# A change to a kernel

A Trainium2 kernel in raw Bass. Each change is traced through the code before it is run; then its result is given, and at the end why.

## The kernel

This version passes the check below. Parts that the changes do not touch are left out, as marked.

~~~python
from contextlib import ExitStack
import concourse.bass as bass
from concourse import mybir
F32 = mybir.dt.float32
F32R = mybir.dt.float32r
I32 = mybir.dt.int32
U32 = mybir.dt.uint32
ALU = mybir.AluOpType
ACT = mybir.ActivationFunctionType
AX_X = mybir.AxisListType.X
P = 128
HID = 256
# ... lines 13 to 16 left out
NG = TOK // TG
TPG = TG // P
# ... lines 19 to 36 left out
    then(dve.tensor_tensor(tied, tied, earlier.unsqueeze(1).broadcast_to(shape), ALU.mult))
    then(dve.tensor_tensor(above, above, tied, ALU.add))
    then(dve.tensor_reduce(both, above, AX_X, ALU.add))
    then(dve.tensor_scalar(first[:, 0], both, 0.5, None, ALU.is_lt))
    then(dve.tensor_scalar(both, both, 1.5, None, ALU.is_lt))
    return dve.tensor_tensor(first[:, 1], both, first[:, 0], ALU.subtract)
def mamba_phase(nc, xres, ident, raw, banks, scratch, tiny, xT, next_loads, keys, split, x, w_xz, w_bc, w_dt, conv_w, conv_b, dt_bias, a_log, d_param, norm_w,
                w_out):
    xT_hi, xT_lo = xT
    ctx_T, wk, ctx_loaded, k_ready = keys
    wq_raw, wq_loaded, wq_copied, wq_split = split
    NCT = w_xz.shape[1]
    HD = 64
    HPT = P // HD
    NH = NCT * HPT
    CB = 2
    SEQ = 256
    BG = TG // SEQ
    TAPS = conv_w.shape[-1]
    CONV = TAPS - 1
    EPS = 1e-5
    N = NG * NCT
    XZ = 2 * KK * P
# ... lines 60 to 66 stand in the diff
        def sb(name, shape, dt=F32):
            return ctx.enter_context(nc.sbuf_tensor("m_" + name, shape, dt))
        def sem(name):
            s = ctx.enter_context(nc.semaphore("m_" + name))
            numbers.append(s.num)
            return s
        a_dram = nc.dram_tensor("a_by_head", [NG, NH, TG], F32, kind="Internal").ap()
        w_dram = nc.dram_tensor("w_split", [NCT, P, 4 * KK * P], F32, kind="Internal").ap()
        neg_half = tiny[:, 0:NT]
        d_ch = tiny[:, NT:NT + NCT]
        cb = tiny[:, NT + NCT:NT + NCT + conv_b.shape[1]]
        cw = sb("cw", [P, conv_w.shape[1], TAPS])
        won = sb("won", [P, NCT, HID])
        ones = sb("ones", [P, 1])
        cb_diag = sb("cb_diag", [P, 2 * BG, 2 * P])
        cb_off = sb("cb_off", [P, 2 * BG, P])
        dt = sb("dt", [P, 2 * TPG, NH])
        cum = sb("cum", [P, 2 * TPG, NH])
        wbc_hi = sb("wbc_hi", [P, KK, CB * P], F32R)
        wbc_lo = sb("wbc_lo", [P, KK, CB * P], F32R)
        wdt_hl = sb("wdt_hl", [P, KK, 2, NH], F32R)
        fold = sb("fold", [P, NH])
        dtb = sb("dtb", [P, NH])
        neg_a = sb("neg_a", [P, NH])
        nw = sb("nw", [P, NCT])
# ... lines 92 to 98 left out
        a_all = [sb(f"a_all{u}", [P, HPT, TG])[:] for u in range(3)]
        mat = sb("mat", [P, 3, 3 * HPT * BG * P])
# ... lines 101 to 113 left out
        dtT = late[:, CB * TG:(CB + 1) * TG]
        aT = late[:, (CB + 1) * TG:(CB + 1) * TG + SEQ]
        t_u = late[:, (CB + 1) * TG + SEQ:(CB + 2) * TG].rearrange("p (t h) -> p t h", t=TPG)
        flat = scratch.rearrange("p t c -> p (t c)")
        bcT = flat[:, 0:CB * TG].rearrange("p (i t) -> p i t", i=CB)
        xn = flat[:, CB * TG:3 * CB * TG].rearrange("p (n c) -> p n c", n=EARLY)
        bps = flat[:, 2 * CB * TG:3 * CB * TG].rearrange("p (i t) -> p i t", i=CB)
        thz = flat[:, 6 * TG:7 * TG]
        t_z = flat[:, 7 * TG:7 * TG + SEQ].rearrange("p (t h) -> p t h", t=TPG)
        wdt = flat[:, 7 * TG + SEQ:7 * TG + SEQ + KK * NH].rearrange("p (k h) -> p k h", k=KK)
        def pb(name, banks=1):
            return ctx.enter_context(nc.psum_tensor("m_" + name, [P, banks * TG], F32))
        shared = [banks[:, b * TG:(b + 1) * TG] for b in range(4)]
        ps_x, ps_z, ps_t = shared[0:2], shared[2], shared[3]
        ps_y, ps_s = pb("ps_y"), pb("ps_s")
        ps_out = pb("ps_out", 2)
        x_loaded = [sem(f"x_loaded{g}") for g in range(NG)]
        wdt_loaded, wbc_loaded, small_loaded, late_loaded = (
            sem(n) for n in ("wdt_loaded", "wbc_loaded", "small_loaded", "late_loaded"))
        wo_loaded = [sem(f"wo_loaded{i}") for i in range(2)]
        raw_loaded = [sem(f"raw_loaded{u}") for u in range(RING)]
        w_stored = [sem(f"w_stored{u}") for u in range(3)]
        w_hi_act, w_hi_pool, w_lo_done, a_stored = (
# ... lines 137 to 144 stand in the diff
            sem(n) for n in ("dtT_ready", "dtT_done", "dt_ready", "dt_step", "dt_exp", "a_exp", "a_neg", "dA_done"))
        cum_ready, cum_done, aT_ready, aT_done = (
            sem(n) for n in ("cum_ready", "cum_done", "aT_ready", "aT_done"))
        halved, bc_ready, bc_scaled, bc_copied, bc_conv, bc_tanh, bc_done = (
            sem(n) for n in ("halved", "bc_ready", "bc_scaled", "bc_copied", "bc_conv", "bc_tanh", "bc_done"))
        cb_ready, cb_done = sem("cb_ready"), sem("cb_done")
        (x_ready, z_ready, t_ready, y_ready, out_ready, sum_ready) = (
            sem(n) for n in ("x_ready", "z_ready", "t_ready", "y_ready", "out_ready", "sum_ready"))
        (x_scaled, gap_done, exp_done, x_tanh, z_tanh, g_squared) = (
            sem(n) for n in ("x_scaled", "gap_done", "exp_done", "x_tanh", "z_tanh", "g_squared"))
        mat_off = sem("mat_off")
        (conv_step, x_silu, z_silu, xdt_done, mat_done, gy_done, g_done, sum_mean, x_added) = (
            sem(n) for n in ("conv_step", "x_silu", "z_silu", "xdt_done", "mat_done", "gy_done", "g_done",
                             "sum_mean", "x_added"))
        (g_summed, r_veps, r_done) = (sem(n) for n in ("g_summed", "r_veps", "r_done"))
        w_loaded, a_loaded = ([sem(f"{n}{u}") for u in range(3)] for n in ("w_loaded", "a_loaded"))
        def batches(ap):
            return ap.rearrange("p (b t) -> p b t", b=BG)
        def tile_bank(n):
            if n >= EARLY:
                return ps_s[:, n % 2 * HID:(n % 2 + 1) * HID]
            return (ps_out[:, 0:HID], ps_out[:, TG:TG + HID], ps_t[:, 0:HID], ps_x[1][:, 0:HID])[n % 4]
        def tile_whole(n):
# ... lines 168 to 176 left out
        def kept(h):
            return slice(h % 2 * TPG, (h % 2 + 1) * TPG)
        def xn_slot(n):
            return n if n < EARLY else n % TPG
        def diagonal(u):
            return mat[:, u, 0:2 * HPT * BG * P].rearrange("p (h c) -> p h c", h=HPT)
        def beside(u):
            return mat[:, u, 2 * HPT * BG * P:].rearrange("p (h c) -> p h c", h=HPT)
        def first_rows(u, h, b):
            at = (h * BG + b) * 2 * P
            pair = mat[:, u, at:].rearrange("p (j t) -> p j t", t=P)
            step = (2 * HPT * BG * P + (h * BG + b) * P - at) // P
            return pair[:, 0:step + 1:step, :]
        def later_rows(u, h, b):
            at = (h * BG + b) * 2 * P + P
            return mat[:, u, at:at + P]
        block = ctx.enter_context(nc.Block())
        @block.sync
        def _(sp):
            x_t = x.rearrange("b (n p) c -> p (b n) c", p=P)
            def x_load(g):
                ts = slice(g * TPG, (g + 1) * TPG)
                sp.dma_start(xres[:, ts, :], x_t[:, ts, :]).then_inc(x_loaded[g], 16)
# ... lines 200 to 206 stand in the diff
                sp.dma_start(w_dram[c], wxz[c % 3].rearrange("p s w k m -> p (s w k m)").bitcast(F32))\
                    .then_inc(w_stored[c % 3], 16)
                if c + RING < NCT:
                    raw_load(c + RING)
            def w_load(n):
                sp.wait_ge(z_ready, n - 2)
                if n == NCT:
                    for u in range(3):
                        sp.wait_ge(w_stored[u], 16 * ((NCT - u + 2) // 3))
                sp.dma_start(wxz[n % 3].rearrange("p s w k m -> p (s w k m)").bitcast(F32), w_dram[n % NCT])\
                    .then_inc(w_loaded[n % 3], 16)
            def a_store(h):
                sp.wait_ge(aT_done, h + 1)
                for i in range(2):
                    sp.dma_start(a_dram[h].rearrange("h (r i t) -> i h r t", i=2, t=P)[i],
                                 aT[i * NH:(i + 1) * NH, :].rearrange("h (r t) -> h r t", t=P))\
                        .then_inc(a_stored, 16)
            def a_load(n):
                g, c, u = n // NCT, n % NCT, n % 3
                if n >= 3:
                    sp.wait_ge(gap_done, HPT * (n - 2))
                if c == 0:
                    sp.wait_ge(a_stored, 32 * (g + 1))
                row = a_dram[g, c * HPT:(c + 1) * HPT, :].rearrange("h t -> (h t)")
                sp.dma_start(a_all[u].rearrange("p h t -> p (h t)"), row.partition_broadcast(P))\
                    .then_inc(a_loaded[u], 16)
            x_load(0)
            x_load(1)
            sp.dma_start(wdt[:], w_dt).then_inc(wdt_loaded, 16)
            sp.dma_start(wbc[:], w_bc).then_inc(wbc_loaded, 16)
            for dst, src in ((cw[:], conv_w), (cb[:], conv_b), (dtb[:], dt_bias.partition_broadcast(P)),
                             (neg_a[:], a_log.partition_broadcast(P))):
                sp.dma_start(dst, src).then_inc(small_loaded, 16)
            for c in range(RING):
                raw_load(c)
            wo_load(0)
# ... lines 243 to 255 stand in the diff
                if k + 5 < N:
                    a_load(k + 5)
                if AHEAD <= k + 4 < NCT:
                    w_store(k + 4)
                elif NCT <= k + 4 < N:
                    w_load(k + 4)
                if j == 24 and 0 <= g < NG - 1:
                    a_store(g + 1)
                if k == (NG - 1) * NCT + 2:
                    sp.wait_ge(w_lo_done, NCT)
                    sp.wait_ge(a_stored, 32 * NG)
                    sp.wait_ge(cb_done, BG * NG)
                    for dst, src, loaded in next_loads:
                        sp.dma_start(dst, src).then_inc(loaded, 16)
        @block.gpsimd
        def _(pool):
            def consts():
                pool.memset(neg_half[:], -0.5).then_inc(consts_done, 1)
                pool.memset(ones[:], 1.0).then_inc(consts_done, 1)
                pool.memset(upto[:], 1.0).then_inc(consts_done, 1)
                pool.memset(neg_after[:], -1.0).then_inc(consts_done, 1)
                pool.memset(mask[:], 1.0).then_inc(consts_done, 1)
                pool.tensor_tensor(fold[:], ident[:, 0:NH], ident[:, NH:P], ALU.add).then_inc(fold_done, 1)
# ... lines 279 to 284 left out
            def ln_root(g):
                ts = slice(g * TPG, (g + 1) * TPG)
                pool.wait_ge(ln_aggr, g + 1)
                pool.tensor_scalar(rstd[:, ts], mv[:, ts, 1], EPS, 0.0, ALU.add, ALU.add).then_inc(ln_veps, 1)
                pool.wait_ge(ln_veps, g + 1)
                pool.tensor_tensor(rstd[:, ts], rstd[:, ts], neg_half[:, ts], ALU.pow).then_inc(ln_rstd, 1)
            def normalise(n):
                pool.wait_ge(ln_rstd, n // TPG + 1)
                pool.wait_ge(xT_ready, n - TPG - (TPG if n < EARLY + TPG else 0) + 1)
                pool.tensor_scalar(xn[:, xn_slot(n), :], xres[:, n, :], mv[:, n, 0:1], rstd[:, n:n + 1],
                                   ALU.subtract, ALU.mult).then_inc(normed_late, 1)
            def small_low():
                pool.wait_ge(small_hi, 2)
                pool.tensor_tensor(wdt_hl[:, :, 1, :], wdt[:], wdt_hl[:, :, 0, :].bitcast(F32), ALU.subtract)\
                    .then_inc(small_lo, 1)
                pool.tensor_tensor(wbc_lo[:], wbc[:], wbc_hi[:].bitcast(F32), ALU.subtract).then_inc(small_lo, 1)
            def part(c, s):
                return wxz[c % 3][:, s].rearrange("p w k m -> p (w k m)")
            def w_high(c):
                pool.wait_ge(raw_loaded[c % RING], 16 * (c // RING + 1))
                pool.wait_ge(z_ready, c - 2)
                pool.wait_ge(w_stored[c % 3], 16 * (c // 3))
                pool.tensor_copy(part(c, 0), w_raw[:, c % RING]).then_inc(w_hi_pool, 1)
            def w_low(c):
                if c < AHEAD:
                    pool.wait_ge(w_hi_act, c + 1)
                else:
# ... lines 312 to 322 stand in the diff
                pool.wait_ge(cb_done, (n // NCT + 1) * BG)
                pool.tensor_tensor(off, off, cb_off[:, g * BG:(g + 1) * BG, :].rearrange("p b t -> p (b t)").unsqueeze(1)
                                   .broadcast_to([P, HPT, BG * P]), ALU.mult).then_inc(mat_off, 1)
            def product(n):
                pool.wait_ge(gy_done, n + 1)
                pool.wait_ge(z_silu, n + 1)
                if n >= 2:
                    pool.wait_ge(out_ready, n - 1)
                    pool.wait_ge(g_squared, n - 1)
                pool.tensor_tensor(gT[:, n % 2, :], gy[:, n % 2, :], zs[:, n % 2, :], ALU.mult).then_inc(g_done, 1)
            def add_square(n):
                g, c = n // NCT, n % NCT
                pool.wait_ge(g_squared, n + 1)
                if c == 0:
                    if g >= 2:
                        pool.wait_ge(sum_ready, g - 1)
                    pool.tensor_copy(g_sum[:, g % 2, :], g_sq[:, n % 2, :]).then_inc(g_summed, 1)
                else:
                    pool.wait_ge(g_summed, n)
                    pool.tensor_tensor(g_sum[:, g % 2, :], g_sum[:, g % 2, :], g_sq[:, n % 2, :], ALU.add)\
                        .then_inc(g_summed, 1)
            def root(g):
                pool.wait_ge(sum_mean, g + 1)
                pool.tensor_scalar(r_out[:], r_out[:], 4 * EPS, 0.0, ALU.add, ALU.add).then_inc(r_veps, 1)
                pool.wait_ge(r_veps, g + 1)
                pool.tensor_tensor(r_out[:], r_out[:], neg_half[:, 0:TPG], ALU.pow).then_inc(r_done, 1)
            consts()
            ln_root(0)
            ln_root(1)
            small_low()
            for c in range(AHEAD):
                w_low(c)
            w_high(AHEAD)
            w_low(AHEAD)
            matrices_off(0)
            for n in range(N):
                g, j = n // NCT, n % NCT
                if j == 1 and n > 1:
                    root(g - 1)
                if n + 1 < N:
                    pool.wait_ge(mat_done, n + 2)
# ... lines 364 to 380 stand in the diff
                    if 7 <= j < 7 + TPG:
                        normalise((g + 2) * TPG + j - 7)
            root(NG - 1)
        @block.scalar
        def _(act):
            def xT_high(n):
                act.wait_ge(xT_ready, tile_whole(n))
                act.activation(xT_hi[:, :, n * P:(n + 1) * P], tile_bank(n).rearrange("p (k t) -> p k t", k=KK),
                               ACT.Copy).then_inc(xT_hi_done, 1)
            def dtT_copy(h):
                act.wait_ge(dtT_ready, h + 1)
                if h >= 1:
                    act.wait_ge(dt_ready, h)
                act.activation(dtT[:], ps_s[:, :], ACT.Copy).then_inc(dtT_done, 1)
            def soft_exp(h):
                act.wait_ge(dt_step, SOFT * h + 2)
                act.activation(t_u[:], t_u[:], ACT.Exp).then_inc(dt_exp, 1)
            def aT_copy(h):
                act.wait_ge(aT_ready, h + 1)
                if h >= 1:
                    act.wait_ge(a_stored, 32 * h)
                act.activation(aT[:], ps_s[:, 0:SEQ], ACT.Copy).then_inc(aT_done, 1)
            def bc_scale(h, i):
                m = h * CB + i
                act.wait_ge(bc_ready, m + 1)
                if h >= 1:
                    act.wait_ge(bc_done, m - CB + 1)
                act.activation(bxc[:, i, :], bc_bank(h, i), ACT.Identity, bias=cb[:, NCT + i:NCT + i + 1],
                               scale=cw[:, NCT + i, TAPS - 1:TAPS]).then_inc(bc_scaled, 1)
            def bc_copy(h, i):
                act.activation(bps[:, i, :], bc_bank(h, i), ACT.Copy).then_inc(bc_copied, 1)
            def bc_tanh_of(h, i):
                act.wait_ge(bc_conv, (h * CB + i + 1) * CONV)
                act.activation(bc_taps(h, i), bxc[:, i, :], ACT.Tanh).then_inc(bc_tanh, 1)
            def w_high(c):
                act.wait_ge(raw_loaded[c % RING], 16)
# ... lines 417 to 423 stand in the diff
                if n >= 2:
                    act.wait_ge(x_silu, n - 1)
                act.activation(xc[:, n % 2, :], ps_x[n % 2][:, :], ACT.Identity, bias=cb[:, c:c + 1],
                               scale=cw[:, c, TAPS - 1:TAPS]).then_inc(x_scaled, 1)
            def gaps(n, h):
                g, c, u = n // NCT, n % NCT, n % 3
                if h == 0:
                    act.wait_ge(a_loaded[u], 16 * (n // 3 + 1))
                    if c == 0:
                        act.wait_ge(cum_done, g + 1)
                    if n >= 3:
                        act.wait_ge(y_ready, n - 2)
                head = c * HPT + h
                for b in range(BG):
                    t = g % 2 * TPG + 2 * b
                    act.activation(first_rows(u, h, b),
                                   a_all[u][:, h, b * SEQ:(b + 1) * SEQ].rearrange("p (j t) -> p j t", t=P),
                                   ACT.Relu, bias=cum[:, t, head:head + 1], scale=-1.0)
                    last = act.activation(later_rows(u, h, b), a_all[u][:, h, b * SEQ + P:(b + 1) * SEQ],
                                          ACT.Relu, bias=cum[:, t + 1, head:head + 1], scale=-1.0)
                last.then_inc(gap_done, 1)
            def decays(n):
                act.wait_ge(gap_done, HPT * (n + 1))
                act.activation(mat[:, n % 3], mat[:, n % 3], ACT.Exp, scale=-1.0).then_inc(exp_done, 1)
# ... lines 448 to 455 left out
            def tanh_z(n):
# ... lines 457 to 459 left out
                act.activation(thz, ps_z[:, :], ACT.Tanh, scale=0.5).then_inc(z_tanh, 1)
            def wq_high():
                act.wait_ge(wq_loaded, 16)
                act.wait_ge(z_ready, N)
                for k in range(KK):
                    act.activation(xT_hi[:, k, :], wq_raw[:, k, :], ACT.Copy).then_inc(wq_copied, 1)
            def prepare_next(n):
                h, j = n // NCT + 1, n % NCT
                if j == 3:
                    bc_scale(h, 0)
                if j == 4:
                    bc_copy(h, 0)
                if j == 6:
                    bc_scale(h, 1)
                if j == 7:
                    bc_copy(h, 1)
                if j == 8:
                    bc_tanh_of(h, 0)
                if j == 9:
                    dtT_copy(h)
                if j == 11:
                    bc_tanh_of(h, 1)
                if j == 13:
                    soft_exp(h)
                if j in (14, 28) and h + 1 < NG:
                    for n in range(2):
                        xT_high((h + 1) * TPG + n + (2 if j == 28 else 0))
                if j == 24:
                    aT_copy(h)
            act.wait_ge(wdt_loaded, 16)
# ... lines 490 to 499 stand in the diff
            act.wait_ge(small_lo, 2)
            bc_scale(0, 0)
            soft_exp(0)
            w_high(1)
            bc_scale(0, 1)
            for n in range(TPG, EARLY):
                xT_high(n)
            w_high(2)
# ... lines 508 to 523 stand in the diff
            tanh_x(0)
            decays(0)
            tanh_z(0)
            scale_x(1)
            gaps(1, 0)
            gaps(1, 1)
            tanh_x(1)
            decays(1)
            tanh_z(1)
# ... lines 533 to 538 stand in the diff
                if n + 2 < N:
                    gaps(n + 2, 0)
                if n + 2 < N:
                    gaps(n + 2, 1)
                if n + 1 < N:
                    tanh_x(n + 1)
                if n == N - 1:
                    wq_high()
                if n >= 1:
                    square(n - 1)
                if n + 1 < N:
                    tanh_z(n + 1)
                if n < N - NCT:
                    prepare_next(n)
                if n + 2 < N:
                    decays(n + 2)
            square(N - 1)
        @block.vector
        def _(dve):
            def tile_stats(n):
                if n % TPG == 0:
                    dve.wait_ge(x_loaded[n // TPG], 16)
                dve.bn_stats(st[:, n, :], xres[:, n, :]).then_inc(ln_stats, 1)
            def tile_aggr(g):
# ... lines 563 to 570 left out
            def xT_low(n):
                dve.wait_ge(xT_hi_done, tile_whole(n))
                ts = slice(n * P, (n + 1) * P)
# ... lines 574 to 607 left out
            def bc_taps_of(h, i, k):
# ... lines 609 to 611 left out
                elif k == 1:
# ... lines 613 to 641 left out
            def matrices(n):
# ... lines 643 to 646 left out
                dve.tensor_tensor(diag, diag, cb_diag[:, g * BG:(g + 1) * BG, :].rearrange("p b t -> p (b t)").unsqueeze(1)
                                  .broadcast_to([P, HPT, BG * 2 * P]), ALU.mult).then_inc(mat_done, 1)
# ... lines 649 to 658 left out
            def x_times_dt(n):
                g, c = n // NCT, n % NCT
                dve.wait_ge(t_ready, n + 1)
                dve.tensor_tensor(xdt[:].rearrange("p t (h d) -> p t h d", h=HPT),
                                  ps_t[:, :].rearrange("p (t h d) -> p t h d", t=TPG, h=HPT),
                                  dt[:, kept(g), c * HPT:(c + 1) * HPT].unsqueeze(3)
                                  .broadcast_to([P, TPG, HPT, HD]), ALU.mult).then_inc(xdt_done, 1)
            def gate(n):
                c = n % NCT
                dve.wait_ge(y_ready, n + 1)
                if n == 0:
                    dve.wait_ge(late_loaded, 16 * (1 + HPT))
# ... lines 671 to 685 left out
            def prepare_next(n):
                h, j = n // NCT + 1, n % NCT
                if h + 1 < NG:
                    if j < TPG:
                        tile_stats((h + 1) * TPG + j)
                    if j == 4:
                        tile_aggr(h + 1)
                    if j in (15, 16, 29, 30):
                        xT_low((h + 1) * TPG + {15: 0, 16: 1, 29: 2, 30: 3}[j])
                if 5 <= j < 5 + CONV:
                    bc_taps_of(h, 0, j - 4)
                if 8 <= j < 8 + CONV:
                    bc_taps_of(h, 1, j - 7)
                if j == 11:
                    bc_silu(h, 0)
                if j == 12:
                    soft_begin(h)
                if j == 13:
                    bc_silu(h, 1)
                if j == 14:
                    soft_first(h)
                    soft_step(LOG1P[-2])
                if 15 <= j < 19:
                    for c in LOG1P[-3 - 2 * (j - 15):-5 - 2 * (j - 15):-1]:
                        soft_step(c)
                if j == 19:
                    soft_end(h)
                if j == 20:
                    masked(h, 0)
                if j == 22:
                    cum_copy(h)
                if j == 26:
                    masked(h, 1)
# ... lines 719 to 745 left out
            xT_low(5)
            cum_copy(0)
            for k in range(1, TAPS):
                bc_taps_of(0, 0, k)
            xT_low(6)
            xT_low(7)
            for k in range(1, TAPS):
                bc_taps_of(0, 1, k)
            bc_silu(0, 0)
            bc_silu(0, 1)
            conv_x(0)
            masked(0, 0)
            masked(0, 1)
            silu_x(0)
            matrices(0)
            silu_z(0)
            for n in range(N):
                turned = n % NCT == 1 and n > 1
                if n >= 1:
                    gate(n - 1)
                if turned:
                    mean_out(n // NCT - 1)
                x_times_dt(n)
                if n + 1 < N:
# ... lines 770 to 781 stand in the diff
                dve.tensor_tensor(xT_lo[:, k, cols], wq_raw[:, k, cols], xT_hi[:, k, cols].bitcast(F32), ALU.subtract)\
                    .then_inc(wq_split, 1)
            wq_low(0, 0)
            gate(N - 1)
            wq_low(0, 1)
            wq_low(1, 0)
            wq_low(1, 1)
            mean_out(NG - 1)
            add_out(NG - 1)
        @block.tensor
        def _(pe):
            def turn(n):
                if n < EARLY:
                    pe.wait_ge(normed, n + 1)
                    xn_n, ps = xn[:, n, :], tile_bank(n)
                    if n >= 4:
                        pe.wait_ge(xT_lo_done, n - 3)
                else:
                    pe.wait_ge(normed_late, n - EARLY + 1)
                    xn_n, ps = xn[:, xn_slot(n), :], tile_bank(n)
                for k in range(KK):
                    last = pe.transpose(ps[:, k * P:(k + 1) * P], xn_n[:, k * P:(k + 1) * P], ident)
                last.then_inc(xT_ready, 1)
            def dt_proj(h):
                pe.wait_ge(xT_lo_done, (h + 1) * TPG)
                if h == 0:
                    pe.wait_ge(small_lo, 1)
                else:
                    pe.wait_ge(bc_copied, h * CB)
                ts = slice(h * TG, (h + 1) * TG)
# ... lines 812 to 841 left out
            def bc(h, i):
                if h == 0:
                    pe.wait_ge(small_lo, 2)
                elif i == 0:
# ... lines 846 to 852 left out
                ts, cols = slice(h * TG, (h + 1) * TG), slice(i * P, (i + 1) * P)
# ... lines 854 to 858 left out
            def c_times_b(h, b):
# ... lines 860 to 865 left out
                elif h == 0:
                    pe.wait_ge(aT_done, 1)
                elif h + 1 < NG:
# ... lines 869 to 877 left out
            def project(n, which, ps, ready):
                ts, u = slice(n // NCT * TG, (n // NCT + 1) * TG), n % 3
# ... lines 880 to 884 left out
            def x_proj(n):
# ... lines 886 to 891 left out
                elif n == 1:
# ... lines 893 to 901 left out
                pe.wait_ge(x_silu, n + 1)
                if n >= 1:
                    pe.wait_ge(xdt_done, n)
                else:
                    pe.wait_ge(xT_lo_done, EARLY)
                for q in range(TPG):
                    last = pe.transpose(ps_t[:, q * P:(q + 1) * P], xs[:, n % 2, q * P:(q + 1) * P], ident)
                last.then_inc(t_ready, 1)
            def scan(n):
                u = n % 3
                pe.wait_ge(xdt_done, n + 1)
                pe.wait_ge(mat_done, n + 1)
                pe.wait_ge(mat_off, n + 1)
                if n >= 1:
                    pe.wait_ge(gy_done, n)
                for b in range(BG):
                    for half, at in ((0, 0), (1, P)):
                        for h in range(HPT):
                            last = pe.matmul(ps_y[h * HD:(h + 1) * HD, b * SEQ + at:(b + 1) * SEQ],
                                             xdt[:, 2 * b + half, h * HD:(h + 1) * HD],
                                             later_rows(u, h, b) if half else first_rows(u, h, b),
                                             start=half == 0, stop=half == 1, skip_group_check=True)
                last.then_inc(y_ready, 1)
# ... lines 925 to 934 stand in the diff
                    last = pe.matmul(ps_out[:, q * HID:(q + 1) * HID], gT[:, n % 2, q * P:(q + 1) * P],
                                     won[:, c, :], start=c == 0 and q % 2 == 0, stop=c == NCT - 1,
                                     skip_group_check=True)
                last.then_inc(out_ready, 1)
            def sums(g):
                pe.wait_ge(g_summed, (g + 1) * NCT)
                if g < NG - 2:
                    pe.wait_ge(xT_lo_done, (g + 3) * TPG)
                elif g < NG - 1:
                    pe.wait_ge(cb_done, (g + 2) * BG)
                for q in range(TPG):
                    last = pe.matmul(ps_s[:, q:q + 1], g_sum[:, g % 2, q * P:(q + 1) * P], ones[:],
                                     start=True, stop=True)
                last.then_inc(sum_ready, 1)
            def context_keys(p):
                if p == 0:
                    pe.wait_ge(ctx_loaded, 16 * 4)
                if p < 2:
                    pe.wait_ge(x_silu, N - 1 + p)
                elif p == 2:
                    pe.wait_ge(z_silu, N)
                else:
                    pe.wait_ge(xdt_done, N)
# ... lines 958 to 961 left out
            def prepare_next(n):
                h, j = n // NCT + 1, n % NCT
                if j == 2:
                    bc(h, 0)
                if j == 5:
                    bc(h, 1)
                if j == 8:
                    dt_proj(h)
                if j == 10:
                    dt_fold(h)
                if j == 13 and h + 1 < NG:
                    pe.wait_ge(dt_step, SOFT * h + 1)
                    turn((h + 1) * TPG)
                    turn((h + 1) * TPG + 1)
                if j == 17:
                    c_times_b(h, 0)
                if j == 21:
                    sum_dA(h)
                if j == 23:
                    turn_sums(h)
                if j == 25:
                    c_times_b(h, 1)
                if j == 27 and h + 1 < NG:
                    pe.wait_ge(cb_done, h * BG + 2)
                    turn((h + 1) * TPG + 2)
                    turn((h + 1) * TPG + 3)
# ... lines 988 to 1002 left out
            for n in range(N):
                transposes(n)
                if n + 2 < N:
                    x_proj(n + 2)
                if n + 1 < N:
                    z_proj(n + 1)
                if n < N - NCT:
                    prepare_next(n)
                if n == N - 1:
                    context_keys(0)
                turned = n % NCT == 1 and n > 1 or n == N - 1
# ... lines 1014 to 1021 left out
            out_proj(N - 1)
# ... lines 1023 to 1030 left out
def cross_attention_phase(nc, xres, ident, raw, banks, xn_ffn, logits, routes, wr_parts, wq_parts, x2_loaded, k_ready, wq_split, retired, next_weights,
# ... lines 1032 to 1048 left out
    with ExitStack() as ctx:
        def sb(name, shape, dt=F32):
            return ctx.enter_context(nc.sbuf_tensor("a_" + name, shape, dt))
        def sem(name):
            return ctx.enter_context(nc.semaphore("a_" + name))
# ... lines 1054 to 1107 left out
        bias_loaded, rows_loaded, wo_loaded = sem("bias_loaded"), sem("rows_loaded"), sem("wo_loaded")
# ... lines 1109 to 1140 left out
        def _(sp):
# ... lines 1142 to 1148 left out
            sp.dma_start(raw[:, 0:NH * HID], wo).then_inc(wo_loaded, 16)
# ... lines 1150 to 1164 left out
        def _(pool):
# ... lines 1166 to 1175 left out
            def ln_root(b):
                ts = slice(b * TB, (b + 1) * TB)
# ... lines 1178 to 1207 left out
        def _(act):
            def xT_high(b):
                act.wait_ge(xT_ready, b + 1)
                act.activation(xT_hi[:, b % 2].rearrange("p k (q t) -> p q k t", q=TB),
                               ps_m[:, :].rearrange("p (q k t) -> p q k t", q=TB, k=KK), ACT.Copy)\
                    .then_inc(xT_hi_done, 1)
# ... lines 1214 to 1226 left out
            def sT_copy(b, i):
# ... lines 1228 to 1230 left out
                act.activation(sT[:, i, :], unit_bank(b, i)[:, :], ACT.Copy).then_inc(sT_done, 1)
            def ss_copy(b):
# ... lines 1233 to 1235 left out
                act.activation(ss[:], ps_m[:, 0:TT], ACT.Copy).then_inc(ss_copied, 1)
            def vw_low(p, n):
# ... lines 1238 to 1241 left out
                for e in range(2):
                    last = act.activation(vw[0:SE, (2 * p + e) % RING, n, :], bank[0:SE, e * HID:(e + 1) * HID], ACT.Copy)
# ... lines 1244 to 1247 left out
            def pT_copy(b, q):
                act.wait_ge(pT_ready, b * TB + q + 1)
                act.activation(pT[:].rearrange("p n t -> p (n t)"), ps_t[:, :], ACT.Copy).then_inc(pT_done, 1)
# ... lines 1251 to 1258 left out
            xT_high(0)
# ... lines 1260 to 1265 left out
            for p in range(NP):
                act.wait_ge(kT_ready, p + 1)
                act.activation(kT[:, :, p * P:(p + 1) * P], ps_k[p].rearrange("p (v t) -> p v t", v=NKV), ACT.Copy)\
# ... lines 1269 to 1272 left out
            xT_high(1)
            for i in range(NU):
                sT_copy(0, i)
            def f_high(b):
# ... lines 1277 to 1279 left out
                elif b >= 1:
                    act.wait_ge(logits_ready, b)
                    act.wait_ge(x2_stored, 32 * b)
                act.activation(x2_parts(b)[0].rearrange("p k (q t) -> p q k t", q=TB),
                               ps_m[:, :].rearrange("p (q k t) -> p q k t", q=TB, k=KK), ACT.Copy)\
                    .then_inc(f_hi_done, 1)
            def logits_copy(b):
                act.wait_ge(logits_ready, b + 1)
                act.activation(logits[:, b * TB:(b + 1) * TB, :].rearrange("p q e -> p (q e)"), ps_m[:, 0:TB * E],
                               ACT.Copy).then_inc(logits_done, 1)
            for b in range(NB):
# ... lines 1291 to 1321 left out
                if b + 2 < NB:
                    xT_high(b + 2)
            act.wait_ge(soft_step, SCORE_IN)
            act.activation(logits[:, 0:ranked, :], logits[:, 0:ranked, :], ACT.Exp, scale=-1.0).then_inc(exp_done, 1)
# ... lines 1326 to 1495 left out
        def _(pe):
# ... lines 1497 to 1505 left out
            def q_pair(b, n):
# ... lines 1507 to 1510 left out
                elif b >= 1:
# ... lines 1512 to 1539 left out
            def scores_T(b, i):
# ... lines 1541 to 1547 left out
                elif i == 0:
                    pe.wait_ge(q_done, b * HP + HP - 3)
                elif i < NU - 1:
# ... lines 1551 to 1569 left out
            def value_weights(p, n):
                if n < 2:
                    if p == 0:
                        pe.wait_ge(wo_loaded, 16)
# ... lines 1574 to 1617 left out
            def f_logits(b):
# ... lines 1619 to 1621 left out
                for q in range(TB):
                    ts = slice(q * P, (q + 1) * P)
# ... lines 1624 to 1697 left out
def ffn_phase(nc, xres, ident, raw, xn, xT_parts, score, routes, wr_parts, inputs_loaded, w_gate_up, w_down, out):
# ... lines 1699 to 1701 left out
    I = w_gate_up.shape[-1]
# ... lines 1703 to 1717 left out
    with ExitStack() as ctx:
        def sb(name, shape, dt=F32):
            return ctx.enter_context(nc.sbuf_tensor("f_" + name, shape, dt))
        def sem(name):
            return ctx.enter_context(nc.semaphore("f_" + name))
# ... lines 1723 to 1755 left out
        before = xg[:, 3, 0:2 * NT * E].rearrange("p (r t e) -> p r t e", r=2, t=NT)
# ... lines 1757 to 1817 left out
        def _(pool):
# ... lines 1819 to 1839 left out
            def w_low(j):
                pool.wait_ge(w_hi_done, 2 * j - 1)
                s = j % SLOTS
                pool.tensor_tensor(wgu_lo[:, s], wgu_raw[:], wgu_hi[:, s].bitcast(F32), ALU.subtract)\
                    .then_inc(w_split, 1)
                pool.tensor_tensor(wd_lo[:, s], wd_raw[:], wd_hi[:, s].bitcast(F32), ALU.subtract)\
                    .then_inc(w_split, 1)
# ... lines 1847 to 1867 left out
            for j in range(2, E_ALL):
# ... lines 1869 to 1879 left out
                w_low(j)
# ... lines 1881 to 1892 left out
        def _(act):
            def next_high(n):
                if n == 0:
                    act.wait_ge(raw_loaded, 32)
                act.activation(piece(wgu_hi[:, 1], wd_hi[:, 1], n), piece(wgu_raw, wd_raw, n), ACT.Copy)\
                    .then_inc(next_hi_done, 1)
            def part_high(it):
                cols = slice(it * P, (it + 1) * P)
                act.activation(wgu_hi[:, 0, :, :, cols], wgu_raw[:, :, :, cols], ACT.Copy).then_inc(part_hi_done, 1)
            def xT_high(i):
                n = DONE + i
                act.wait_ge(xT_ready, i + 1)
                act.activation(xT_hi[:, :, n * P:(n + 1) * P],
                               ps_xT[i % 2][:, 0:KK * P].rearrange("p (k t) -> p k t", k=KK),
                               ACT.Copy).then_inc(xT_hi_done, 1)
# ... lines 1908 to 1910 left out
            def dense(d):
                def to_hi(k):
# ... lines 1913 to 1919 left out
                    act.activation(h_hi[u % 2][:, it, :], h[:, n % 2, 0:TG], ACT.Copy).then_inc(h_hi_done, 1)
                for k in range(HT):
# ... lines 1922 to 1925 left out
                    elif d == 1:
# ... lines 1927 to 1930 left out
                    if d == 0 and k == 0:
                        xT_high(0)
                        xT_high(1)
                        for it in range(2, IT):
                            part_high(it)
                    if d == 0 and k == 3:
                        act.activation(wd_hi[:, 0], wd_raw, ACT.Copy).then_inc(w_hi_done, 1)
                    if d == 0 and k == 1:
                        act.wait_ge(route_step, 1)
                        act.activation(score[:, DONE:, :], score[:, DONE:, :], ACT.Exp, scale=-1.0).then_inc(score_exp, 1)
# ... lines 1941 to 1943 left out
            def gT_high(t):
# ... lines 1945 to 1947 left out
                act.activation(gT_hi[:, t % 2], ps_gT[:, 0:KK * P].rearrange("p (k t) -> p k t", k=KK), ACT.Copy)\
# ... lines 1949 to 1956 left out
            def hT_high(t):
# ... lines 1958 to 1962 left out
                act.activation(th_hi[t % 2], ps_hT[:, 0:I].rearrange("p (i t) -> p i t", i=IT), ACT.Copy)\
                    .then_inc(hT_hi_done, 1)
            def y_out(t):
# ... lines 1966 to 1968 left out
                act.activation(y[:, t % XR, :], ps_y[:, 0:HID], ACT.Copy).then_inc(y_done, 1)
# ... lines 1970 to 1985 left out
        def _(dve):
            def part_low(it):
                cols = slice(it * P, (it + 1) * P)
# ... lines 1989 to 1995 left out
            def xT_low(i):
                n = DONE + i
                dve.wait_ge(xT_hi_done, i + 1)
                ts = slice(n * P, (n + 1) * P)
# ... lines 2000 to 2081 left out
            def dense(d):
# ... lines 2083 to 2096 left out
                for u in range(UNITS):
                    for k in range(u * IT, (u + 1) * IT):
# ... lines 2099 to 2103 left out
                        elif d == 1:
# ... lines 2105 to 2170 left out
        def _(pe):
# ... lines 2172 to 2178 left out
            def late_logits():
                pe.wait_ge(xT_lo_done, LATE)
                for n in range(DONE, NT):
                    ts = slice(n * P, (n + 1) * P)
# ... lines 2183 to 2187 left out
            def dense(d):
                s = (E_ALL - 1) * d % SLOTS
                def gate_up(u):
                    ts = slice(u * TG, (u + 1) * TG)
# ... lines 2192 to 2195 left out
                    for it in range(IT):
# ... lines 2197 to 2200 left out
                        for g, (bank, free, ready) in enumerate(((ps_gate, silu_done, gate_ready),
# ... lines 2202 to 2204 left out
                            elif d == 1:
                                pe.wait_ge(chunk_done, NCH * TILES)
                            cols = slice(it * P, (it + 1) * P)
# ... lines 2208 to 2219 left out
                def down(u):
# ... lines 2221 to 2225 left out
                    for q in range(TPG):
                        if u > 0:
                            pe.wait_ge(out_added, (unit - 1) * TPG + q // 2 * 2 + 2)
                        elif d == 1:
# ... lines 2230 to 2418 left out
~~~

## The check

Each version is built for the chip and then run in the instruction-level simulator with its race detector on. The run must end, and the outputs must be finite and agree with the reference within bounds. A version can fail by a data race, a semaphore race, a deadlock, NaN or inf, wrong values, a read of memory that it has not written, or a refusal by the build. The simulator fills memory that was never written with NaN and refuses most reads of bytes that still belong to an earlier tile.

## Change 1, to the kernel above

~~~diff
--- before.py
+++ after.py
@@ -60,7 +60,6 @@
     RING = 4
     AHEAD = 3
     EARLY = 2 * TPG
-    WO_ACT = NCT // 2
     SOFT = 3 + len(LOG1P)
     numbers = []
     with ExitStack() as ctx:
@@ -137,8 +136,8 @@
             sem(n) for n in ("w_hi_act", "w_hi_pool", "w_lo_done", "a_stored"))
         consts_done, fold_done, ln_stats, ln_aggr, ln_veps, ln_rstd = (
             sem(n) for n in ("consts_done", "fold_done", "ln_stats", "ln_aggr", "ln_veps", "ln_rstd"))
-        small_hi, small_lo, won_act, won_pool = (
-            sem(n) for n in ("small_hi", "small_lo", "won_act", "won_pool"))
+        small_hi, small_lo, won_done = (
+            sem(n) for n in ("small_hi", "small_lo", "won_done"))
         normed, normed_late, xT_ready, xT_hi_done, xT_lo_done = (
             sem(n) for n in ("normed", "normed_late", "xT_ready", "xT_hi_done", "xT_lo_done"))
         dtT_ready, dtT_done, dt_ready, dt_step, dt_exp, a_exp, a_neg, dA_done = (
@@ -200,7 +199,7 @@
             def raw_load(c):
                 sp.dma_start(w_raw[:, c % RING], w_xz[:, c, :]).then_inc(raw_loaded[c % RING], 16)
             def wo_load(i):
-                cs = (slice(0, WO_ACT), slice(WO_ACT, NCT))[i]
+                cs = slice(i * NCT // 2, (i + 1) * NCT // 2)
                 sp.dma_start(won[:, cs, :], w_out[:, cs, :]).then_inc(wo_loaded[i], 16)
             def w_store(c):
                 sp.wait_ge(w_lo_done, c + 1)
@@ -243,13 +242,14 @@
             sp.dma_start(nw[:], norm_w).then_inc(late_loaded, 16)
             for i in range(HPT):
                 sp.dma_start(d_ch[i * HD:(i + 1) * HD, :], d_param[i].partition_broadcast(HD)).then_inc(late_loaded, 16)
-            for c in range(AHEAD):
+            w_store(0)
+            wo_load(1)
+            for c in range(1, AHEAD):
                 w_store(c)
             x_load(2)
             a_store(0)
             for n in range(3):
                 a_load(n)
-            wo_load(1)
             x_load(3)
             for k in range(-2, N):
                 g, j = k // NCT, k % NCT
@@ -312,11 +312,6 @@
                     pool.wait_ge(w_hi_pool, c - AHEAD + 1)
                 pool.tensor_tensor(part(c, 1), w_raw[:, c % RING], part(c, 0).bitcast(F32), ALU.subtract)\
                     .then_inc(w_lo_done, 1)
-            def weigh_out(c):
-                if c == WO_ACT:
-                    pool.wait_ge(wo_loaded[1], 16)
-                    pool.wait_ge(late_loaded, 16 * (1 + HPT))
-                pool.tensor_scalar(won[:, c, :], won[:, c, :], nw[:, c:c + 1], None, ALU.mult).then_inc(won_pool, 1)
             def matrices_off(n):
                 g, off = n // NCT % 2, beside(n % 3)
                 pool.wait_ge(exp_done, n + 1)
@@ -364,17 +359,16 @@
                     matrices_off(n + 1)
                 if n + 4 < NCT:
                     w_high(n + 4)
-                    w_low(n + 4)
                 if n < N - 1:
                     product(n)
+                if n + 4 < NCT:
+                    w_low(n + 4)
                 if n % NCT > 0:
                     add_square(n - 1)
                 if n == N - 1:
                     product(n)
                 if n % NCT == NCT - 1:
                     add_square(n)
-                if n < NCT - WO_ACT:
-                    weigh_out(WO_ACT + n)
                 if g < NG - 2:
                     if j == 5:
                         ln_root(g + 2)
@@ -417,7 +411,7 @@
                 act.activation(wxz[c][:, 0].rearrange("p w k m -> p (w k m)"), w_raw[:, c % RING], ACT.Copy)\
                     .then_inc(w_hi_act, 1)
             def weigh_out(c):
-                act.activation(won[:, c, :], won[:, c, :], ACT.Copy, scale=nw[:, c:c + 1]).then_inc(won_act, 1)
+                act.activation(won[:, c, :], won[:, c, :], ACT.Copy, scale=nw[:, c:c + 1]).then_inc(won_done, 1)
             def scale_x(n):
                 c = n % NCT
                 act.wait_ge(x_ready, n + 1)
@@ -490,10 +484,10 @@
             act.activation(wdt_hl[:, :, 0, :], wdt[:], ACT.Copy).then_inc(small_hi, 1)
             act.wait_ge(wbc_loaded, 16)
             act.activation(wbc_hi[:], wbc[:], ACT.Copy).then_inc(small_hi, 1)
+            for n in range(TPG):
+                xT_high(n)
             act.wait_ge(small_loaded, 16 * 4)
             act.activation(neg_a[:], neg_a[:], ACT.Exp).then_inc(a_exp, 1)
-            for n in range(TPG):
-                xT_high(n)
             w_high(0)
             dtT_copy(0)
             act.wait_ge(halved, 2)
@@ -508,16 +502,17 @@
             scale_x(0)
             act.wait_ge(wo_loaded[0], 16)
             act.wait_ge(late_loaded, 16 * (1 + HPT))
-            for c in range(0, 3):
+            for c in range(0, 11):
                 weigh_out(c)
             aT_copy(0)
-            for c in range(3, 6):
+            for c in range(11, 14):
                 weigh_out(c)
             bc_tanh_of(0, 0)
-            for c in range(6, 9):
+            for c in range(14, 17):
                 weigh_out(c)
             bc_tanh_of(0, 1)
-            for c in range(9, WO_ACT):
+            act.wait_ge(wo_loaded[1], 16)
+            for c in range(17, 26):
                 weigh_out(c)
             gaps(0, 0)
             gaps(0, 1)
@@ -533,6 +528,8 @@
             gaps(2, 0)
             gaps(2, 1)
             decays(2)
+            for c in range(26, NCT):
+                weigh_out(c)
             for n in range(1, N):
                 if n + 1 < N:
                     scale_x(n + 1)
@@ -770,12 +767,12 @@
                     conv_x(n + 1)
                 if turned:
                     add_out(n // NCT - 1)
+                if n < N - NCT:
+                    prepare_next(n)
                 if n + 1 < N:
                     matrices(n + 1)
                     silu_x(n + 1)
                     silu_z(n + 1)
-                if n < N - NCT:
-                    prepare_next(n)
             def wq_low(k, half):
                 cols = slice(half * TOK // 2, (half + 1) * TOK // 2)
                 dve.wait_ge(wq_copied, k + 1)
@@ -925,10 +922,8 @@
             def out_proj(n):
                 g, c = n // NCT, n % NCT
                 pe.wait_ge(g_done, n + 1)
-                if n < WO_ACT:
-                    pe.wait_ge(won_act, n + 1)
-                elif n < NCT:
-                    pe.wait_ge(won_pool, n - WO_ACT + 1)
+                if n < NCT:
+                    pe.wait_ge(won_done, n + 1)
                 if c == 0 and g > 0:
                     pe.wait_ge(x_added, g * TPG)
                 for q in range(TPG):
~~~

### Trace

**1. Hunks in order.**
- `WO_ACT` is deleted. Semaphores `won_act` and `won_pool` become one, `won_done`.
- `wo_load(i)` slices `won` by `i * NCT // 2`.
- SP issues `wo_load(1)` right after `w_store(0)`, not after the first `a_load`s.
- Pool loses `weigh_out`, with its waits on `wo_loaded[1]` and `late_loaded`. `w_low(n + 4)` moves behind `product(n)`.
- Act's `weigh_out` increments `won_done`. `xT_high(0..3)` moves ahead of the wait on `small_loaded` and the Exp on `neg_a`.
- Act weighs all chunks in ranges 0–11, 11–14, 14–17, 17–26 and 26–`NCT`, with a wait on `wo_loaded[1]` before 17.
- DVE runs `prepare_next(n)` before `matrices(n + 1)`, `silu_x` and `silu_z`.
- PE `out_proj` waits `won_done >= n + 1` for `n < NCT`.

**2. Value of NCT.** `NCT = w_xz.shape[1]` is not printed as a number. `HD = 64`, `HPT = P // HD` = 2, `NH = NCT * HPT`. The fold adds `ident[:, 0:NH]` to `ident[:, NH:P]`, which needs equal widths: NH = 128 − NH, so NH = 64. `aT[i * NH:(i + 1) * NH, :]` for i = 0, 1 over 128 partitions agrees. Thus NCT = 32 and the old `WO_ACT` was 16. The uses of j up to 30 also fit.

**3. The DMA halves of won.** `slice(i * NCT // 2, (i + 1) * NCT // 2)`: for i = 0 this is 0:16, for i = 1 it is 16:32. Python evaluates `1 * 32 // 2` as 16 and `2 * 32 // 2` as 32. The halves equal the former ones. `wo_loaded[0]` reaching 16 therefore covers chunks 0 to 15 only, and chunks 16 to 31 are covered by `wo_loaded[1]`.

**4. Act's weighing loops, by hand.** Act waits `wo_loaded[0]` at 16 and `late_loaded` at 16·3, so `nw` has landed.
- `range(0, 11)`: chunks 0..10, first half.
- `aT_copy(0)`, then `range(11, 14)`: chunks 11, 12, 13, first half.
- `bc_tanh_of(0, 0)`, then `range(14, 17)`: chunks 14, 15 and 16.
- `bc_tanh_of(0, 1)`, then `act.wait_ge(wo_loaded[1], 16)`, then chunks 17..25.

Chunk 16 is in the second half, yet its activation stands before the wait. It reads `won[:, 16, :]` and writes the same bytes in place. Does anything else order it after the second load?

**5. Search for another order.** `wo_load(1)` increments only `wo_loaded[1]`. Once Pool's `weigh_out` is gone, the only printed wait on it is the Act wait that follows chunk 16. Could Act learn of the landing through SP? The later SP transfers include `w_store(1)`, `w_store(2)`, `x_load(2)`, `a_store(0)` and the `a_load`s. `aT_copy(0)` has no `a_stored` wait at h = 0. `bc_tanh_of` waits `bc_conv`, a DVE count. Act waits on none of these transfers before chunk 16, and the Trainium skill's DMA page states that completion is not FIFO per issuing engine, and that ordering comes from the completion semaphore at its full count.

So the DMA's write of `won[:, 16, :]` and Act's read and write of it are unordered. If the transfer lands late, it also overwrites the scaled chunk with unscaled weights, or the activation reads unfilled bytes.

**6. Which symptom is likelier at chunk 16?** `wo_load(1)` is issued once `w_lo_done` is 1, which follows Act's `w_high(0)`, well before the weighing. It moves 128 × 16 × 256 × 4 = 2 MiB. Act then does `dtT_copy`, `bc_scale`, `soft_exp`, more `w_high`, four `xT_high` and sixteen weighings before chunk 16. By the ScalarE page an activation of 256 elements with a pointer operand costs roughly half a microsecond, so sixteen take about 8 µs. The bytes have probably landed in simulated time, though other queued DMAs may delay them. The missing edge exists on every schedule; stale or NaN bytes only on some.

**7. Do the new waits deadlock?** Act's wait on `wo_loaded[1]` needs SP past `w_store(0)`, which needs `w_lo_done` 1. That needs Pool `w_low(0)`, which waits `w_hi_act` 1 from Act's earlier `w_high(0)`. `raw_load(4)` issued inside `w_store(0)` carries no wait. The chain runs backwards in Act's program, so it ends.

**8. Pool's `w_low(n + 4)` after `product(n)`.** `product(n)` waits `gy_done` n + 1 from DVE's `gate(n)` in iteration n + 1, after `silu_z(n + 1)`. PE before that has run `x_proj(n + 2)` and `z_proj(n + 1)`, needing split weights up to chunk n + 2. Pool did `w_low(n + 3)` in the preceding trip. At n = 0: chunks 0..2 come from the first loop, 3 from `w_low(AHEAD)`, and 4 is not needed by PE until `x_proj(4)` in trip 2. No cycle there. At n = 27 the last `w_low(31)` works the same way.

**9. DVE's `prepare_next` before `matrices(n + 1)`.** Its waits reach back to Act and PE `prepare_next` work of the same or an earlier trip. `bc_silu(h, 0)` at j = 11 uses the tanh Act made at j = 8; `soft_first` at 14 uses the Exp of 13; `masked(h, 0)` at 20 uses PE's product of 17. PE's wait on `cb_done` at j = 27 is met by `masked(h, 1)` at j = 26. Act in those trips needs `conv_x(n + 1)`, still earlier on DVE. The body waits of several helpers are left out, so nothing finer is claimed; the printed lines show no cycle.

**10. `won_done` counts.** One increment per chunk in order 0..31 from one engine, and `out_proj(n)` waits n + 1. Chunks 26..31 are scaled after `decays(2)` and before Act's loop, ahead of `out_proj(26)`. The count is sound. It does not repair chunk 16, because it counts Act's activation and not the DMA.

**11. `xT_high` before the Exp.** It waits on `xT_ready`, and the Exp touches only `neg_a` with its own `a_exp`. The later wait on `small_loaded` still precedes `bc_scale(0, 0)`, which reads `cb` and `cw`. That one closes.

**12. Weighing.** The one fault is certain on every schedule: `weigh_out(16)` reads and writes `won[:, 16, :]` before any wait on the DMA that fills it. The race detector should report it, whether or not the bytes have landed. An unwritten read is the second possibility, if the load is not yet issued. The forecast is a data race on `won`.

Verdict before the run: it fails with a data race (chance of passing: 3 in 100).

### Result

The version failed with a data race.

~~~text
RaceCondition: Single-core race (core 0)
READ(m_won) without proper synchronization with prior op WRITE(m_won) that updates m_wo_loaded1 to 16, but this READ only waited on m_wo_loaded1 >= 0. The prior op is SDMA packets on HWDGE queue of SP (qSPDynamicHW) engines 0,1,2,3,4,5,6,7,8,9,10,11,12,13,14,15 (#18 on engine 0).
Prior Instruction I-92 :  SP DMACopy out=[dt.float32@m_won_set+4096:[[8192, 128], [1, 4096]]] in=[dt.float32@in_w_out_set+4096:[[8192, 128], [1, 4096]]] queue=qSPDynamicHW mode=Copy oob_is_err=True cce_op=AluOpType.bypass single_packet=False ant_dge_precooked=True  update:S[m_wo_loaded1]+=16
Current Instruction I-2501 : ACT Activation out=[dt.float32@m_won_set+4096:[[8192, 128], [1, 256]]] in=[dt.float32@m_won_set+4096:[[8192, 128], [1, 256]], 0, dt.float32@m_nw_set+16:[[32, 128], [1, 1]], 0] func=ActivationFunctionType.Copy  update:S[m_won_done]++1
~~~

## Trying a fix

Steps 4 and 5 found it: SP's I-92 fills `won` from element 4096, chunk 16, under `m_wo_loaded1`, and Act's I-2501 is `weigh_out(16)`, issued with only 0 awaited. Chunk 16 must follow the existing wait; moving it there keeps order and total.

~~~diff
--- before.py
+++ after.py
@@ -509,9 +509,9 @@
                 weigh_out(c)
             bc_tanh_of(0, 0)
-            for c in range(14, 17):
+            for c in range(14, 16):
                 weigh_out(c)
             bc_tanh_of(0, 1)
             act.wait_ge(wo_loaded[1], 16)
-            for c in range(17, 26):
+            for c in range(16, 26):
                 weigh_out(c)
             gaps(0, 0)
~~~

Chunks 0 to 15 now follow `wo_loaded[0]` and chunks 16 to 31 follow `wo_loaded[1]`, each at 16. The order and the 32 increments of `won_done` stay, so `out_proj` keeps its count, and no new wait can close a cycle. What remains is a second fault hidden so far, most likely in the moved `prepare_next` of DVE or `w_low` of Pool, whose helpers are partly left out. Passing is likely. Chance of passing: 90 in 100.

The patched version passed the check.

The run confirms that the check accepts chunk 16 behind `act.wait_ge(wo_loaded[1], 16)` and shows no second fault; the patched version was not run on a chip. Of the two moves that the try names, only DVE's `prepare_next` has helpers left out; Pool's `w_low` is printed in full. The patch cures the fault and keeps every other part of the change. It gives up only the place of `weigh_out(16)` ahead of `bc_tanh_of(0, 1)`. Moving the wait above the unchanged `range(14, 17)` would order the same accesses. No run tested another hunk alone.

## Why change 1 failed

The rule comes from the Trainium skill's DMA page: only the completion semaphore at its full count says that the data has landed.

Before the change, Act stopped at `WO_ACT`, and Pool's `weigh_out` waited on the second load at `c == WO_ACT`.

The outputs of a real run could be wrong: if the transfer is late, the activation reads bytes that are not yet loaded, or the DMA overwrites the scaled chunk. How often that would happen was not measured.

The trace in hindsight. Step 4 decided it, and step 5 closed the other routes. Step 2's NCT = 32 is borne out by the `nw` stride of 32 and by the row stride 8192 = 32 × 256 of `won`. Step 9 rests on helpers left out, as it says. The patched version keeps `prepare_next(n)` ahead of `matrices(n + 1)` and passes, so the check found no deadlock or race in that order, though the printed lines alone do not prove it.

To carry over. When a loop over chunks is re-cut around a semaphore wait, compare each range's last index with the slice that each DMA fills: the first chunk of the second load must be ordered after that load's completion, for example by a wait on its semaphore, either on the engine that uses the chunk or through another engine that has waited.
